# A change to a kernel

A Trainium2 kernel in raw Bass. Each change is traced through the code before it is run; then its result is given, and at the end why.

## The inputs

The reference program's inputs, by name, type and shape:

~~~text
x: float32 [16, 64, 512]
ctx_4096: float32 [16, 64, 512]
pos_BxS2: int32 [16, 64]
mask_BxSxS2_ik0: int32 [16, 64, 64]
L0_attn_w_attn: float32 [512, 1536]
L0_attn_b_attn: float32 [1536]
L0_attn_w_proj: float32 [512, 512]
L0_attn_b_proj: float32 [512]
L0_xattn_Wq: float32 [512, 4096]
L0_xattn_Wk: float32 [512, 1024]
L0_xattn_Wv: float32 [512, 1024]
L0_xattn_Wo: float32 [4096, 512]
L0_ffn_base_W: float32 [512, 512]
L0_ffn_router_W: float32 [8, 512]
L0_ffn_lora_A: float32 [8, 512, 16]
L0_ffn_lora_B: float32 [8, 16, 512]
L1_attn_wq: float32 [4096, 512]
L1_attn_wk: float32 [1024, 512]
L1_attn_wv: float32 [1024, 512]
L1_attn_wo: float32 [512, 4096]
L1_xattn_Wq: float32 [512, 512]
L1_xattn_bq: float32 [512]
L1_xattn_Wk: float32 [512, 512]
L1_xattn_bk: float32 [512]
L1_ffn_gate_q: int32 [1376, 512]
L1_ffn_gate_scale: float32 [1376]
L1_ffn_gate_A: float32 [512, 32]
L1_ffn_gate_B: float32 [32, 1376]
L1_ffn_up_q: int32 [1376, 512]
L1_ffn_up_scale: float32 [1376]
L1_ffn_up_A: float32 [512, 32]
L1_ffn_up_B: float32 [32, 1376]
L1_ffn_down_q: int32 [512, 1376]
L1_ffn_down_scale: float32 [512]
L1_ffn_down_A: float32 [1376, 32]
L1_ffn_down_B: float32 [32, 512]
~~~

## The kernel

This version passes the check below. Parts that the changes do not touch are left out, as marked.

~~~python
import math
from contextlib import ExitStack
import concourse.bass as bass
import numpy as np
from concourse import mybir
F32 = mybir.dt.float32
F32R = mybir.dt.float32r
I32 = mybir.dt.int32
U32 = mybir.dt.uint32
ALU = mybir.AluOpType
ACT = mybir.ActivationFunctionType
AXX = mybir.AxisListType.X
P = 128
B, S, D = 16, 64, 512
TOK = B * S
NT = TOK // P
KC = D // P
HALF = TOK // 2
NH, HD = 32, 128
KVH = 8
GROUP = NH // KVH
NPAIR = KVH // 2
A_HD = D // NH
WINDOW = S + TOK + S
EXPERTS, RANK = 8, 16
INNER, LR_RANK = 1376, 32
NI = -(-INNER // P)
EPS = 1e-5
OFF = -3.0e38
ROPE_ROWS = 512
BLK = 1024
FB = 512
NRAW = 2
def f32(ap):
    return ap.bitcast(F32)
def build_program(nc, io):
    ctx = ExitStack()
    def sb(stack, name, shape, dt=F32):
        return stack.enter_context(nc.sbuf_tensor("sb_" + name, shape, dt))
    def sem(name):
        return ctx.enter_context(nc.semaphore(name))
    xtok = sb(ctx, "xtok", [P, NT, D])
    xT = [sb(ctx, f"xT{i}", [P, KC, TOK], F32R) for i in range(2)]
    ident = sb(ctx, "ident", [P, P])
    zero = sb(ctx, "zero", [P, 1])
    raw = [sb(ctx, f"raw{i}", [P, BLK]) for i in range(NRAW)]
    bankA = [ctx.enter_context(nc.psum_tensor(f"bankA{i}", [P, 512], F32)) for i in range(2)]
    bankT = [ctx.enter_context(nc.psum_tensor(f"bankT{i}", [P, 512], F32)) for i in range(2)]
    bankY = [ctx.enter_context(nc.psum_tensor(f"bankY{i}", [P, 512], F32)) for i in range(2)]
    bankO = ctx.enter_context(nc.psum_tensor("bankO", [P, 2, 512], F32))
    raw_of = {phase: [sem(f"{phase}_raw{i}") for i in range(NRAW)] for phase in "AGCEF"}
    def load_ahead(sp, w_low, blocks, w_raw, sources):
        sp.wait_ge(w_low, blocks)
        for i, (dst, src) in enumerate(sources):
            sp.dma_start(dst, src).then_inc(w_raw[i], 16)
    def group_sources(first):
        return [(raw[i][:], io["w_attn"][first * 10 + i]) for i in range(NRAW)]
    def high_part(dst, src):
        return nc.gpsimd.tensor_tensor(dst, src, zero[0:src.shape[0]].to_broadcast([src.shape[0], src.shape[1]]), ALU.add)
    def product(out, pairs, start=True, stop=True):
        for i, (lhs, rhs) in enumerate(pairs):
            last = nc.tensor.matmul(out, lhs, rhs, start=start and i == 0, stop=stop and i == len(pairs) - 1)
        return last
    def three(lhs, rhs):
        return [(lhs[0], rhs[0]), (lhs[0], rhs[1]), (lhs[1], rhs[0])]
    def window(kt, b, *lead):
# ... lines 67 to 73 stand in the diff
    epsilon = sb(ctx, "ln_epsilon", [P, 1])
    LN_GROUPS = [(0, 4), (4, 6), (6, 8)]
    ln_banks = [bankT[0], bankT[1], bankA[0], bankA[1], bankY[0], bankY[1], bankT[0], bankT[1]]
    EARLY = range(4)
    def ln_roots(act, n, g):
# ... lines 79 to 97 stand in the diff
        nc.vector.bn_stats(stats[:, t, :], xtok[:, t, :]).then_inc(ln_stat, 1)
        dve.wait_ge(ln_stat, n * NT + t + 1)
        nc.vector.bn_aggr(moments[:, t, :], stats[:, t, :]).then_inc(ln_mean, 1)
        g = {5 - early: 0, 6: 1, 7: 2}.get(t)
        if g is not None:
            part = slice(*LN_GROUPS[g])
            dve.wait_ge(ln_sqrt, n * len(LN_GROUPS) + g + 1)
# ... lines 105 to 110 stand in the diff
    def ln_low_parts(dve, n, tiles=range(NT)):
        for t in tiles:
            dve.wait_ge(ln_high, n * NT + t + 1)
            nc.vector.tensor_tensor(xT[1][:, :, t * P:(t + 1) * P], ln_banks[t][:].rearrange("p (k c) -> p k c", k=KC),
                                    f32(xT[0][:, :, t * P:(t + 1) * P]), ALU.subtract).then_inc(ln_low, 1)
    def ln_high_parts(act, n, tiles=range(NT)):
        for t in tiles:
            act.wait_ge(ln_tr, n * NT + t + 1)
            nc.scalar.activation(xT[0][:, :, t * P:(t + 1) * P],
                                 ln_banks[t][:].rearrange("p (k c) -> p k c", k=KC), ACT.Copy).then_inc(ln_high, 1)
    def ln_tensor(pe, n, tiles=range(4, NT)):
        for t in tiles:
            wait_normalised(pe, n, t)
            if t >= 6:
                pe.wait_ge(ln_low, n * NT + t - 5)
            for k in range(KC):
                done = nc.tensor.transpose(ln_banks[t][:, k * P:(k + 1) * P], xtok[:, t, k * P:(k + 1) * P], ident[:])
            done.then_inc(ln_tr, 1)
    raw_small = [raw[0][:, i * FB:(i + 1) * FB] for i in range(NRAW)]
    def store(sp, n):
        for t in range(NT):
            wait_normalised(sp, n, t)
            sp.dma_start(io["out"][:, t, :], xtok[:, t, :]).then_inc(out_done, 16)
        sp.wait_ge(out_done, NT * 16)
    cmem = ExitStack()
    cT = [sb(cmem, f"cT{i}", [P, KC, TOK], F32R) for i in range(2)]
    def softmax_stages(tag):
        return {k: sem(f"{tag}_{k}") for k in ("masked", "max", "sub", "exp", "sum", "inv", "prob")}
    def in_turns(*steps):
        steps = [s for s in steps if s]
        while steps:
            steps = [s for s in steps if next(s, steps) is not steps]
    UNITS = KC * NT
    HEADS = NH // KC
    LAST_CHUNK = UNITS - NT
    AHEAD = 3
    v_raw = [sem(f"A_vraw{k}") for k in range(KC)]; w_raw = raw_of["A"]
    w_high = sem("A_whigh"); w_low = sem("A_wlow"); zeroed = sem("A_zeroed"); v_zero = sem("A_vzero")
    in_xT = [sem(f"A_inxT{k}") for k in range(KC)]; in_high = sem("A_inhigh"); in_low = sem("A_inlow"); in_tok = sem("A_intok")
    clamped = sem("A_clamped"); gathered = sem("A_gathered"); small = sem("A_small"); pbias = sem("A_pbias"); pones = sem("A_pones")
    a_ready = sem("A_aready"); v_early = sem("A_vearly"); v_late = sem("A_vlate"); first = sem("A_first")
    k_moved = sem("A_kmoved"); k_done = sem("A_kdone"); q_done = sem("A_qdone")
    s_ready = sem("A_sready"); st = softmax_stages("A")
    t_ready = sem("A_tready"); pt_done = sem("A_ptdone"); o_ready = sem("A_oready"); o_done = sem("A_odone")
    e_high = sem("A_ehigh"); e_low = sem("A_elow"); o_high = sem("A_ohigh"); o_low = sem("A_olow")
    y_ready = sem("A_yready"); y_done = sem("A_ydone")
    with ExitStack() as mem:
        with ExitStack() as early:
            table_rows = sb(early, "table_rows", [P, NT, 2 * P])
        wqk = [sb(mem, f"Awqk{i}", [P, 2, KC, P], F32R) for i in range(2)]
        wbig = [sb(mem, f"Awbig{i}", [P, KC, D], F32R) for i in range(2)]
        V = sb(mem, "AV", [P, KC, B, P])
        with ExitStack() as early:
            rawx = sb(early, "rawx", [P, KC, TOK])
            rawv = sb(early, "rawv", [P, KC, D])
        kd = [sb(mem, f"Akd{h}", [P, NT, 4, S]) for h in range(2)]
        oS = [[sb(mem, f"AoS{i}{p}", [P, KC, P], F32R) for p in range(2)] for i in range(3)]
        qz = [sb(mem, f"Aqz{h}", [P, KC, 4, S]) for h in range(2)]
        kt = sb(mem, "Akt", [P, KC, 2, S])
        first_o = sb(mem, "AfirstO", [P, NT, P])
        alibi = sb(mem, "Aalibi", [P, KC, D])
        bqk = sb(mem, "Abqk", [P, 2, KC]); bv = sb(mem, "Abv", [P, KC]); ones = sb(mem, "Aones", [96, P], F32R); bp = sb(mem, "Abp", [96, D], F32R)
        pos = sb(mem, "Apos", [P, NT], I32); row = sb(mem, "Arow", [P, NT], U32)
        own = sb(mem, "Aown", [P, 4])
        sc = [sb(mem, f"Asc{i}", [P, HEADS, S]) for i in range(3)]
        bpr = sc[2][:].rearrange("p j k -> p (j k)")
        pt = [sb(mem, f"Apt{i}", [P, D]) for i in range(2)]
        mx = sb(mem, "Amx", [P, 2, HEADS]); sm = sb(mem, "Asm", [P, 2, HEADS]); ri = sb(mem, "Ari", [P, 2, HEADS])
        kqbank = [bankY[0][:], bankY[1][:], bankO[:, 0, :], bankO[:, 1, :]]
        LOW, HIGH = slice(0, S), slice(S, P)
        flat = lambda ws: [w[:].rearrange("p k n -> p (k n)") for w in ws]
        order = [("qk", 0), ("qk", 1)] + [("v", k) for k in range(KC)] + [("c", 0), ("c", 1), ("qk", 2), ("qk", 3), ("c", 2), ("p", 0), ("p", 1)]
        order += [("qk", 4), ("qk", 5), ("c", 3), ("qk", 6), ("qk", 7)]
# ... lines 184 to 199 left out
        def v_drained(engine, t):
            engine.wait_ge(v_late if t >= 4 else v_early, 4 * (t % 4 + 1))
        with nc.Block() as block:
            @block.sync
            def _(sp):
# ... lines 205 to 230 left out
                sp.dma_start(xtok[:], io["x_tok"]).then_inc(in_tok, 16)
# ... lines 232 to 270 left out
            def _(pe):
# ... lines 272 to 312 left out
                def attend(n):
# ... lines 314 to 322 left out
                    elif n >= 2:
# ... lines 324 to 374 left out
            def _(act):
# ... lines 376 to 385 left out
                def keys(c, h):
# ... lines 387 to 390 left out
                    nc.scalar.activation(kt[LOW], src[LOW], ACT.Identity, bias=bqk[LOW, 1, c:c + 1]).then_inc(k_moved, 1)
                    for e in range(2):
                        nc.scalar.activation(kt[HIGH, :, e, :], src[HIGH, :, 1 - e, :], ACT.Identity, bias=bqk[HIGH, 1, c:c + 1]).then_inc(k_moved, 1)
                def keys_by_head(c, h):
# ... lines 395 to 397 left out
                    for j in range(4):
                        nc.scalar.activation(kd[h][:, :, j, :], kt[:].rearrange("p r e s -> p (r e) s"), ACT.Copy, scale=own[:, j:j + 1]).then_inc(k_done, 1)
                def queries(c, h):
# ... lines 401 to 404 left out
                    nc.scalar.activation(qz[h][LOW, :, 0:4:3, :], src[LOW], ACT.Identity, bias=bqk[LOW, 0, c:c + 1]).then_inc(q_done, 1)
                    for e in range(2):
                        nc.scalar.activation(qz[h][HIGH, :, 2 - e, :], src[HIGH, :, e, :], ACT.Identity, bias=bqk[HIGH, 0, c:c + 1]).then_inc(q_done, 1)
# ... lines 408 to 411 left out
                def move(n):
# ... lines 413 to 415 left out
                    if n < LAST_CHUNK:
                        nc.scalar.activation(V[:, c - 1, t, :] if c else first_o[:, t, :], src, ACT.Identity, bias=bv[:, c:c + 1]).then_inc(o_done, 1)
                    else:
                        if t >= 3:
                            act.wait_ge(y_ready, t - 2)
                        nc.scalar.activation(oS[t % 3][0][:, c, :], src, ACT.Identity, bias=bv[:, c:c + 1]).then_inc(o_high, 1)
# ... lines 422 to 427 left out
                def weights_high(x):
# ... lines 429 to 435 left out
                    elif kind == "p" and i == 0:
# ... lines 437 to 453 left out
                for n in range(UNITS):
# ... lines 455 to 460 left out
                    if n == UNITS - 2:
                        ln_roots(act, 0, 0)
# ... lines 463 to 474 left out
                ln_rest(act, 0)
            @block.vector
            def _(dve):
# ... lines 478 to 487 left out
                def front(n):
# ... lines 489 to 492 left out
                    elif n == 2:
                        dve.wait_ge(pbias, 3)
                    nc.vector.scalar_tensor_tensor(s3.rearrange("p j k -> p (j k)"), bankA[n % 2][:], 1.0 / A_HD, alibi[:, n // NT, :], ALU.mult, ALU.add).then_inc(st["masked"], 1)
# ... lines 496 to 501 left out
                def back(n):
                    s3 = sc[n % 3][:]
                    dve.wait_ge(st["exp"], n + 1)
                    nc.vector.tensor_reduce(sm[:, n % 2, :], s3, AXX, ALU.add).then_inc(st["sum"], 1)
# ... lines 506 to 510 left out
                    nc.vector.tensor_tensor(s3, s3, ri[:, n % 2, :].unsqueeze(2).to_broadcast([P, HEADS, S]), ALU.mult).then_inc(st["prob"], 1)
# ... lines 512 to 517 left out
                def low_last(t):
                    dve.wait_ge(o_high, t + 1)
                    nc.vector.scalar_tensor_tensor(oS[t % 3][1][:, KC - 1, :], bankO[:, t % 2, 0:P], bv[:, KC - 1:KC], f32(oS[t % 3][0][:, KC - 1, :]),
                                                   ALU.add, ALU.subtract).then_inc(o_low, 1)
                    dve.wait_ge(o_low, t + 1)
                def residual(t):
                    dve.wait_ge(y_ready, t + 1)
                    nc.vector.tensor_tensor(xtok[:, t, :], xtok[:, t, :], bankY[t % 2][:], ALU.add).then_inc(y_done, 1)
# ... lines 526 to 600 left out
    group_sems = [raw_of["G"], softmax_stages("G")] + [sem("G_" + name) for name in group_names]
    tabled = sem("G_tabled"); flipped = sem("G_flipped"); bounded = sem("G_bounded"); in_bound = sem("G_inbound")
    def grouped_attention(tag, norm, first, source, rope, following):
# ... lines 604 to 606 left out
        with ExitStack() as mem:
            with ExitStack() as early:
                sb(early, f"{tag}rows", [P, NT, 2 * P])
                mask = sb(early, f"{tag}mask", [P, NT, P], I32); hidden = sb(early, f"{tag}hidden", [P, NT, P])
# ... lines 611 to 616 left out
            V = sb(mem, f"{tag}V", [P, NT, 2 * HD])
# ... lines 618 to 647 left out
            def run(engine, start, turn):
                start(Part(first, START, START_BLOCKS))
                with engine.Fori(first, final) as it:
                    turn(Part(it, TURN, TURN_BLOCKS))
                turn(Part(final, LAST, LAST_BLOCKS))
            with nc.Block() as block:
# ... lines 654 to 680 left out
                def _(pe):
# ... lines 682 to 684 left out
                    def flip(*tiles):
                        for t in tiles:
# ... lines 687 to 691 left out
                    def wait_drained(part, x):
# ... lines 693 to 695 left out
                        elif kind == "V":
# ... lines 697 to 699 left out
                    def take(part, x):
# ... lines 701 to 703 left out
                        elif part.order is not START:
# ... lines 705 to 708 left out
                    def project(part, x):
                        bank, (kind, n) = take(part, x), x
                        if part.order is START and not (rope and kind in "KV"):
                            tiles = {"V": max(2 * n + 2, 4), "K": NT // 2 * (n % 2 + 1), "Q": NT // 2 * (n // 4 + 1), "S": NT // 2}[kind]
                            pe.wait_ge(ln_low, norm * NT + tiles)
# ... lines 714 to 720 left out
                        elif kind == "Q":
# ... lines 722 to 725 left out
                        elif kind == "V":
# ... lines 727 to 765 left out
                    def start(part):
                        if rope:
                            pe.wait_ge(gathered, 16 * NT)
                        for x in START:
                            if rope and x == ("V", 0):
                                pe.wait_ge(ln_low, norm * NT + 4)
# ... lines 772 to 774 left out
                    def turn(part):
                        for u in range(SLOTS):
# ... lines 777 to 786 left out
                            elif not rope and u % NT >= 2:
# ... lines 788 to 811 left out
                def _(act):
# ... lines 813 to 828 left out
                    def exp(part, u):
                        act.wait_ge(st["sub"], part.unit(u) + 1)
                        flat = sc[u % 4][:].rearrange("p a b k -> p (a b k)")
                        nc.scalar.activation(flat, flat, ACT.Exp, scale=HD ** -0.5).then_inc(st["exp"], 1)
                    def weights_high(part, name):
# ... lines 834 to 838 left out
                        elif name in ("o1", "o3"):
# ... lines 840 to 845 left out
                    def start(part):
                        for x in START:
                            if x[0] == "V":
                                values(part, x[1])
                            elif x[0] == "S":
# ... lines 851 to 855 left out
                    def turn(part):
                        for u in range(SLOTS):
# ... lines 858 to 878 left out
                            elif units:
# ... lines 880 to 882 left out
                            if part.final and u == SLOTS - 1:
                                ln_roots(act, norm + 1, 0)
# ... lines 885 to 890 left out
                            if part.final and u == SLOTS - 1:
                                ln_rest(act, norm + 1)
                    run(act, start, turn)
                @block.vector
                def _(dve):
# ... lines 896 to 900 left out
                    if rope:
                        def to_table(*tiles):
                            for t in tiles:
# ... lines 904 to 906 left out
                        nc.vector.tensor_scalar(hidden[:], mask[:], 0, -1.0e9 * HD ** 0.5, ALU.is_equal, ALU.mult).then_inc(bounded, 1)
                        to_table(2, 3)
                        nc.vector.tensor_scalar(bound[:], mask[:], 0, -OFF, ALU.not_equal, ALU.mult).then_inc(bounded, 1)
                        to_table(4, 5)
                        dve.wait_ge(bounded, 2)
                        nc.vector.tensor_tensor(bound[:], bound[:], hidden[:], ALU.add).then_inc(bounded, 1)
# ... lines 913 to 915 left out
                    def rotate(part, *banks):
                        for x in banks:
# ... lines 918 to 920 left out
                            nc.vector.tensor_tensor(to, bankA[part.buffer(x)][:].rearrange("p (b s) -> p b s", s=S),
                                                    table[:, 0, half].rearrange("p (b s) -> p b s", s=S), ALU.mult).then_inc(roped, 1)
                            nc.vector.tensor_tensor(b[:], b[:], table[:, 1, half], ALU.mult).then_inc(turned, 1)
# ... lines 924 to 926 left out
                            nc.vector.tensor_tensor(to, to, b[:].rearrange("p (b s) -> p b s", s=S), ALU.add).then_inc(qk_done, 1)
# ... lines 928 to 940 left out
                    def back(part, u):
                        s4 = sc[u % 4][:].rearrange("p a b k -> p (a b) k")
                        dve.wait_ge(st["exp"], part.unit(u) + 1)
                        nc.vector.tensor_reduce(sm[:, u % 2, :], s4, AXX, ALU.add).then_inc(st["sum"], 1)
# ... lines 945 to 949 left out
                        nc.vector.tensor_tensor(s4, s4, ri[:, u % 2, :].unsqueeze(2).to_broadcast([P, 4, S]), ALU.mult).then_inc(st["prob"], 1)
                    def residual(part, u):
                        t = u % NT
                        dve.wait_ge(y_ready, part.unit(u) + 1)
                        nc.vector.tensor_tensor(xtok[:, t, :], xtok[:, t, :], bankY[u % 2][:], ALU.add).then_inc(y_done, 1)
# ... lines 955 to 970 left out
                    def turn(part):
                        for u in range(SLOTS):
# ... lines 973 to 986 left out
                            elif units:
# ... lines 988 to 1014 left out
    w_raw = raw_of["C"]; w_high = sem("C_whigh"); w_low = sem("C_wlow")
    small = sem("C_small"); a_ready = sem("C_aready"); a_done = sem("C_adone"); route = sem("C_route"); route_exp = sem("C_rexp")
    t_ready = sem("C_tready"); m_high = sem("C_mhigh"); m_low = sem("C_mlow"); y_ready = sem("C_yready"); y_done = sem("C_ydone")
    ER = EXPERTS * RANK
    with ExitStack() as mem:
        war = [sb(mem, f"Cwar{i}", [P, KC, 256], F32R) for i in range(2)]
        wb = [sb(mem, f"Cwb{i}", [P, KC, D], F32R) for i in range(2)]
        wup = [sb(mem, f"Cwup{i}", [P, D], F32R) for i in range(2)]
        mid = sb(mem, "Cmid", [P, NT, ER]); lg = sb(mem, "Clg", [P, NT, EXPERTS])
        earlier = sb(mem, "Cearlier", [P, EXPERTS, EXPERTS])
        top = sb(mem, "Ctop", [P, NT]); pr = sb(mem, "Cpr", [P, NT, EXPERTS]); gate = sb(mem, "Cgate", [P, NT, EXPERTS])
        above = sb(mem, "Cabove", [P, NT, EXPERTS, EXPERTS]); ties = sb(mem, "Cties", [P, NT, EXPERTS, EXPERTS])
        mT = [sb(mem, f"CmT{i}", [P, TOK], F32R) for i in range(2)]
        ybank = [bankY[0][:], bankY[1][:], bankO[:, 0, :], bankO[:, 1, :]]
        flat = lambda pair: [w[:].rearrange("p k n -> p (k n)") for w in pair]
        blocks = [(io["war"], P, BLK, flat(war))]
        blocks += [(io["wb"][:, i * BLK:(i + 1) * BLK], P, BLK, [w[:, i * BLK:(i + 1) * BLK] for w in flat(wb)]) for i in range(2)]
        blocks += [(io["wup"], P, D, [w[:] for w in wup])]
        with nc.Block() as block:
            @block.sync
            def _(sp):
                sp.dma_start(earlier[:], io["earlier"]).then_inc(small, 16)
                block_loader(sp, blocks, raw, w_raw, w_low)
                load_ahead(sp, w_low, len(blocks), raw_of["G"], group_sources(NPAIR))
            @block.gpsimd
            def _(pool):
                for n, (_, rows, cols, dst) in enumerate(blocks):
                    split_block(pool, n, rows, cols, dst, raw, w_raw, w_high, w_low)
            @block.tensor
            def _(pe):
                tok = lambda t: slice(t * P, (t + 1) * P)
                ln_tensor(pe, 1)
                pe.wait_ge(w_low, 1)
                for t in range(NT):
                    pe.wait_ge(ln_low, NT + max(t + 1, 4))
                    if t >= 2:
                        pe.wait_ge(a_done, 2 * (t - 1))
                    product(bankA[t % 2][:, 0:256], [x for k in range(KC) for x in three([s[:, k, tok(t)] for s in xT], [w[:, k, :] for w in war])]).then_inc(a_ready, 1)
                def dense(t):
                    if t >= 4:
                        pe.wait_ge(y_done, t - 3)
                    product(ybank[t % 4], [x for k in range(KC) for x in three([s[:, k, tok(t)] for s in xT], [w[:, k, :] for w in wb])], stop=False)
                def experts(t):
                    product(ybank[t % 4], three([m[:, tok(t)] for m in mT], [w[:] for w in wup]), start=False).then_inc(y_ready, 1)
                pe.wait_ge(w_low, 3)
                for t in range(4):
                    dense(t)
                pe.wait_ge(w_low, 4)
                pe.wait_ge(route, 15)
                for t in range(NT):
                    done = nc.tensor.transpose(bankT[t // 4][:, t % 4 * P:(t % 4 + 1) * P], mid[:, t, :], ident[:])
                    if t % 4 == 3:
                        done.then_inc(t_ready, 1)
                pe.wait_ge(m_low, 1)
                experts(0)
                experts(1)
                for t in range(4, NT):
                    dense(t)
                    if t == 6:
                        pe.wait_ge(m_low, 2)
                    experts(t - 2)
                experts(NT - 2)
                experts(NT - 1)
                ln_tensor(pe, 2, EARLY)
            @block.scalar
            def _(act):
                ln_high_parts(act, 1)
                for t in range(NT):
                    act.wait_ge(a_ready, t + 1)
                    nc.scalar.activation(mid[:, t, :], bankA[t % 2][:, 0:ER], ACT.Copy).then_inc(a_done, 1)
                    nc.scalar.activation(lg[:, t, :], bankA[t % 2][:, ER:ER + EXPERTS], ACT.Copy).then_inc(a_done, 1)
                act.wait_ge(route, 2)
                nc.scalar.activation(pr[:].rearrange("p t e -> p (t e)"), pr[:].rearrange("p t e -> p (t e)"), ACT.Exp).then_inc(route_exp, 1)
                for h in range(2):
# ... lines 1089 to 1095 stand in the diff
                dve.wait_ge(y_done, t + 1)
                ln_follow(dve, 2, t, early=1)
            @block.vector
            def _(dve):
                ln_low_parts(dve, 1)
                wide = lambda v: v[:].unsqueeze(2).to_broadcast([P, NT, EXPERTS])
                pairs = [P, NT, EXPERTS, EXPERTS]
                steps = [0]
                def step(ins):
                    ins.then_inc(route, 1)
                    steps[0] += 1
                    dve.wait_ge(route, steps[0])
                dve.wait_ge(a_done, 2 * NT)
                dve.wait_ge(small, 16)
                step(nc.vector.tensor_reduce(top[:], lg[:], AXX, ALU.max))
                nc.vector.tensor_tensor(pr[:], lg[:], wide(top), ALU.subtract).then_inc(route, 1)
                steps[0] += 1
                dve.wait_ge(route_exp, 1)
                step(nc.vector.tensor_reduce(top[:], pr[:], AXX, ALU.add))
                step(nc.vector.reciprocal(top[:], top[:]))
                step(nc.vector.tensor_tensor(pr[:], pr[:], wide(top), ALU.mult))
                other, own = pr[:].unsqueeze(2).to_broadcast(pairs), pr[:].unsqueeze(3).to_broadcast(pairs)
                step(nc.vector.tensor_tensor(above[:], other, own, ALU.is_gt))
                step(nc.vector.tensor_tensor(ties[:], other, own, ALU.is_equal))
                step(nc.vector.tensor_tensor(ties[:].rearrange("p t a b -> p t (a b)"), ties[:].rearrange("p t a b -> p t (a b)"),
                                             earlier[:].rearrange("p a b -> p (a b)").unsqueeze(1).to_broadcast([P, NT, EXPERTS * EXPERTS]), ALU.mult))
                step(nc.vector.tensor_tensor(above[:], above[:], ties[:], ALU.add))
                step(nc.vector.tensor_reduce(gate[:].rearrange("p t e -> p (t e)"), above[:].rearrange("p t a b -> p (t a) b"), AXX, ALU.add))
                step(nc.vector.scalar_tensor_tensor(gate[:], gate[:], 2.0, pr[:], ALU.is_lt, ALU.mult))
                step(nc.vector.tensor_reduce(top[:], gate[:], AXX, ALU.add))
                step(nc.vector.reciprocal(top[:], top[:]))
                step(nc.vector.scalar_tensor_tensor(gate[:], gate[:], 2.0, wide(top), ALU.mult, ALU.mult))
                nc.vector.tensor_tensor(mid[:].rearrange("p t (e r) -> p t e r", e=EXPERTS), mid[:].rearrange("p t (e r) -> p t e r", e=EXPERTS),
                                        gate[:].unsqueeze(3).to_broadcast([P, NT, EXPERTS, RANK]), ALU.mult).then_inc(route, 1)
                for h in range(2):
                    dve.wait_ge(m_high, h + 1)
                    nc.vector.tensor_tensor(mT[1][:, h * HALF:(h + 1) * HALF], bankT[h][:], f32(mT[0][:, h * HALF:(h + 1) * HALF]), ALU.subtract).then_inc(m_low, 1)
                for t in range(NT):
                    add(dve, t)
    grouped_attention("D", 2, NPAIR, xT, False, (raw_of["E"], [(raw[i][:], io["wk2"][:, i * BLK:(i + 1) * BLK]) for i in range(NRAW)]))
    w_raw = raw_of["E"]; w_high = sem("E_whigh"); w_low = sem("E_wlow")
    small = sem("E_small"); a_ready = sem("E_aready"); q_done = sem("E_qdone"); s_ready = sem("E_sready"); st = softmax_stages("E")
    t_ready = sem("E_tready"); p_high = sem("E_phigh"); p_low = sem("E_plow"); y_ready = sem("E_yready"); y_done = sem("E_ydone")
    with ExitStack() as mem:
        w2 = [[sb(mem, f"Ew{a}{i}", [P, KC, KC, P], F32R) for i in range(2)] for a in range(2)]
        ft = [sb(mem, f"Eft{i}", [P, NT, D], F32R) for i in range(2)]
        qk = [sb(mem, f"Eqk{a}", [P, KC, TOK]) for a in range(2)]
        bias = sb(mem, "Ebias", [P, 2, KC]); same = sb(mem, "Esame", [P, P])
        sc = [sb(mem, f"Esc{i}", [P, 2, P]) for i in range(4)]
        pT = [sb(mem, f"EpT{i}", [P, NT, P], F32R) for i in range(2)]
        mx = sb(mem, "Emx", [P, 4, 2]); sm = sb(mem, "Esm", [P, 4, 2])
        PIECES = [(a, m, h) for h in range(2) for a in (1, 0) for m in range(KC)]
        blocks = []
        for a, name in ((1, "wk2"), (0, "wq2")):
            fl = [w[:].rearrange("p m k n -> p (m k n)") for w in w2[a]]
            blocks += [(io[name][:, i * BLK:(i + 1) * BLK], P, BLK, [f[:, i * BLK:(i + 1) * BLK] for f in fl]) for i in range(2)]
        blocks += [(io["ctx_tok"][:, i * BLK:(i + 1) * BLK], P, BLK, [f[:].rearrange("p t n -> p (t n)")[:, i * BLK:(i + 1) * BLK] for f in ft]) for i in range(4)]
        with nc.Block() as block:
            @block.sync
            def _(sp):
                sp.dma_start(bias[:], io["bias2"]).then_inc(small, 16)
                sp.dma_start(same[:], io["same"]).then_inc(small, 16)
                block_loader(sp, blocks, raw, w_raw, w_low)
                load_ahead(sp, w_low, len(blocks), raw_of["F"], [(raw_small[0][:, 0:KC * 2 * LR_RANK], io["a_gu"]), (raw_small[1], io["q_gu"][0, 0].bitcast(F32))])
            @block.gpsimd
            def _(pool):
                for n, (_, rows, cols, dst) in enumerate(blocks):
                    split_block(pool, n, rows, cols, dst, raw, w_raw, w_high, w_low)
            @block.tensor
            def _(pe):
                def pieces(*numbers):
                    for n in numbers:
                        a, m, h = PIECES[n]
                        if h == 0 and m % 2 == 0:
                            pe.wait_ge(w_low, 2 * (1 - a) + m // 2 + 1)
                        if n < 2:
                            pe.wait_ge(ln_low, 3 * NT + 3 + n)
                        if a == 0:
                            pe.wait_ge(ln_low, 3 * NT + NT // 2 * (h + 1))
# ... lines 1175 to 1177 left out
                        product(bankA[n % 2][:], [x for k in range(KC) for x in three([w[:, m, k, :] for w in w2[a]], [s[:, k, cols] for s in (xT, cT)[a]])]).then_inc(a_ready, 1)
                def scores(u):
                    pe.wait_ge(q_done, 8 * (u // 2 + 1))
                    if u >= 2:
                        pe.wait_ge(st["masked"], u - 1)
                    for j in range(2):
                        tok = slice((2 * u + j) * P, (2 * u + j + 1) * P)
                        done = product(bankO[:, u % 2, j * P:(j + 1) * P], [(qk[0][:, m, tok], qk[1][:, m, tok]) for m in range(KC)])
                    done.then_inc(s_ready, 1)
                def flip(u):
                    pe.wait_ge(st["prob"], u + 1)
                    if u >= 2:
                        pe.wait_ge(p_low, u - 1)
                    for j in range(2):
                        done = nc.tensor.transpose(bankT[u % 2][:, j * P:(j + 1) * P], sc[u][:, j, :], ident[:])
                    done.then_inc(t_ready, 1)
                def attend(*tiles):
                    for t in tiles:
                        if t == 0:
                            pe.wait_ge(w_low, 8)
                        pe.wait_ge(p_low, t // 2 + 1)
                        if t >= 2:
                            pe.wait_ge(y_done, t - 1)
                        product(bankY[t % 2][:], three([p[:, t, :] for p in pT], [f[:, t, :] for f in ft])).then_inc(y_ready, 1)
                ln_tensor(pe, 3)
                pieces(0, 1, 2, 3, 4, 5, 6, 7, 8)
                scores(0)
                pieces(9)
                scores(1)
                pieces(10)
                flip(0)
                pieces(11)
                flip(1)
                pieces(12)
                attend(0, 1)
                pieces(13)
                attend(2)
                pieces(14, 15)
                attend(3)
                scores(2)
                scores(3)
                flip(2)
                attend(4)
                flip(3)
                attend(5, 6, 7)
                ln_tensor(pe, 4, EARLY)
            @block.scalar
            def _(act):
                def pieces(*numbers):
                    for n in numbers:
                        a, m, h = PIECES[n]
                        act.wait_ge(a_ready, n + 1)
                        nc.scalar.activation(qk[a][:, m, h * HALF:(h + 1) * HALF], bankA[n % 2][:], ACT.Identity, bias=bias[:, a, m:m + 1]).then_inc(q_done, 1)
                def exp(u):
                    act.wait_ge(st["sub"], u + 1)
                    for j in range(2):
                        done = nc.scalar.activation(sc[u][:, j, :], sc[u][:, j, :], ACT.Exp, bias=mx[:, u, j:j + 1], scale=D ** -0.5, accum_out=sm[:, u, j:j + 1])
                    done.then_inc(st["exp"], 1)
                def high(u):
                    act.wait_ge(t_ready, u + 1)
                    nc.scalar.activation(pT[0][:, 2 * u:2 * u + 2, :].rearrange("p t k -> p (t k)"), bankT[u % 2][:, 0:2 * P], ACT.Copy).then_inc(p_high, 1)
                ln_high_parts(act, 3)
                act.wait_ge(small, 32)
                pieces(0, 1, 2, 3, 4, 5, 6, 7, 8)
                exp(0)
                pieces(9)
                exp(1)
                pieces(10)
                high(0)
                pieces(11)
                high(1)
                pieces(12, 13, 14, 15)
                exp(2)
                high(2)
# ... lines 1252 to 1258 stand in the diff
                    dve.wait_ge(s_ready, u + 1)
                    nc.vector.tensor_tensor(sc[u][:], bankO[:, u % 2, 0:2 * P].rearrange("p (t k) -> p t k", t=2), same[:].unsqueeze(1).to_broadcast([P, 2, P]), ALU.min).then_inc(st["masked"], 1)
                    dve.wait_ge(st["masked"], u + 1)
                    nc.vector.tensor_reduce(mx[:, u, :], sc[u][:], AXX, ALU.max).then_inc(st["max"], 1)
                    dve.wait_ge(st["max"], u + 1)
                    nc.vector.tensor_scalar(mx[:, u, :], mx[:, u, :], -D ** -0.5, None, ALU.mult).then_inc(st["sub"], 1)
                def back(u):
                    dve.wait_ge(st["exp"], u + 1)
                    nc.vector.reciprocal(sm[:, u, :], sm[:, u, :]).then_inc(st["inv"], 1)
                    dve.wait_ge(st["inv"], u + 1)
                    nc.vector.tensor_tensor(sc[u][:], sc[u][:], sm[:, u, :].unsqueeze(2).to_broadcast([P, 2, P]), ALU.mult).then_inc(st["prob"], 1)
                def low(u):
                    dve.wait_ge(p_high, u + 1)
                    part = [p[:, 2 * u:2 * u + 2, :].rearrange("p t k -> p (t k)") for p in pT]
                    nc.vector.tensor_tensor(part[1], bankT[u % 2][:, 0:2 * P], f32(part[0]), ALU.subtract).then_inc(p_low, 1)
                def residual(*tiles):
                    for t in tiles:
                        dve.wait_ge(y_ready, t + 1)
                        nc.vector.tensor_tensor(xtok[:, t, :], xtok[:, t, :], bankY[t % 2][:], ALU.add).then_inc(y_done, 1)
                        dve.wait_ge(y_done, t + 1)
                        ln_follow(dve, 4, t, early=1)
                ln_low_parts(dve, 3)
                dve.wait_ge(small, 32)
                front(0)
                back(0)
                front(1)
                back(1)
                low(0)
                low(1)
                residual(0, 1, 2, 3)
                front(2)
                back(2)
                front(3)
                low(2)
                back(3)
                residual(4)
                low(3)
                residual(5, 6, 7)
    cmem.close()
    ZERO, STEP, LR = 7.5, 0.005, 0.02
    w_raw = raw_of["F"]; w_high = sem("F_whigh"); w_low = sem("F_wlow")
    small = sem("F_small"); lr_ready = sem("F_lrready"); lr_high = sem("F_lrhigh"); lr_low = sem("F_lrlow")
    gu_ready = sem("F_guready"); scaled = sem("F_scaled"); g_sum = sem("F_gsum"); u_sum = sem("F_usum"); act_done = sem("F_act")
    d_moved = sem("F_dmoved"); d_sum = sem("F_dsum"); h_done = sem("F_h"); h_high = sem("F_hhigh"); h_low = sem("F_hlow"); d_ready = sem("F_dready")
    y_ready = sem("F_yready"); y_scaled = sem("F_yscaled"); y_sum = sem("F_ysum"); y_done = sem("F_ydone")
    NU = NI * 2
    with ExitStack() as mem:
        wgu = [[sb(mem, f"Fwgu{i}{a}", [P, KC, P], F32R) for a in range(2)] for i in range(2)]
        wd = sb(mem, "Fwd", [P, NI, D], F32R)
        a_gu = [sb(mem, f"Fagu{i}", [P, KC, 2 * LR_RANK], F32R) for i in range(2)]
        b_gu = sb(mem, "Fbgu", [3 * LR_RANK, NI, 2, P], F32R)
        a_d = sb(mem, "Fad", [P, NI, 2, LR_RANK], F32R)
        b_d = sb(mem, "Fbd", [3 * LR_RANK, D], F32R)
        stack = [sb(mem, f"Fstack{i}", [3 * LR_RANK, TOK], F32R) for i in range(2)]
        hT = [sb(mem, f"FhT{i}", [P, NI, TOK], F32R) for i in range(2)]
        gs = [raw[1][:, i * HALF:(i + 1) * HALF] for i in range(2)]
        us = [sb(mem, f"Fus{i}", [P, HALF]) for i in range(2)]
        scale = sb(mem, "Fscale", [P, 2, NI]); dscale = sb(mem, "Fdscale", [P, D])
        bgu_flat = b_gu[:].rearrange("p i a n -> p (i a n)")
        blocks = [(io["a_gu"], P, KC * 2 * LR_RANK, "split", [w[:].rearrange("p k n -> p (k n)") for w in a_gu], None)]
        chunk_at = []
        for i in range(NI):
            for a in range(2):
                blocks.append((io["q_gu"][i, a].bitcast(F32), P, FB, "levels", wgu[i % 2][a][:].rearrange("p k n -> p (k n)"), i))
            if i % 2 == 0:
                cols = slice(i * 2 * P, min(i + 2, NI) * 2 * P)
                blocks.append((io["b_gu"][:, cols], 3 * LR_RANK, cols.stop - cols.start, "stack", bgu_flat[:, cols], None))
            chunk_at.append(len(blocks))
        first_d = len(blocks)
        blocks.append((io["a_d"], P, NI * LR_RANK, "pairs", [a_d[:, :, i, :] for i in range(2)], None))
        blocks.append((io["b_d"], 3 * LR_RANK, D, "stack", b_d[:], None))
        blocks += [(io["q_d"][i].bitcast(F32), P, FB, "levels", wd[:, i, :], None) for i in range(NI)]
        sets = [(bankA[0][:], bankA[1][:], bankY[0][:], bankY[1][:]), (bankT[0][:], bankT[1][:], bankO[:, 0, :], bankO[:, 1, :])]
        with nc.Block() as block:
            @block.sync
            def _(sp):
                sp.dma_start(scale[:], io["gu_scale"]).then_inc(small, 16)
# ... lines 1336 to 1339 left out
            def _(pool):
                for n, (_, rows, cols, kind, dst, i) in enumerate(blocks):
# ... lines 1342 to 1344 left out
                    elif kind == "pairs":
                        wide = src.rearrange("p (k n) -> p k n", n=LR_RANK)
                        pool.wait_ge(w_raw[n % 2], 16 * (n // 2 + 1))
                        nc.gpsimd.tensor_tensor(dst[0], wide, zero[:].unsqueeze(2).to_broadcast([P, NI, LR_RANK]), ALU.add).then_inc(w_high, 1)
                        pool.wait_ge(w_high, n + 1)
                        nc.gpsimd.tensor_tensor(dst[1], wide, f32(dst[0]), ALU.subtract).then_inc(w_low, 1)
                    elif kind == "stack":
# ... lines 1352 to 1357 left out
                    else:
# ... lines 1359 to 1361 left out
                        nc.gpsimd.tensor_scalar(dst, src.bitcast(I32), -ZERO, 1.0, ALU.add, ALU.mult).then_inc(w_low, 1)
                        pool.sem_inc(w_high, 1)
            @block.tensor
            def _(pe):
                ln_tensor(pe, 4)
                pe.wait_ge(w_low, 1)
                for h in range(2):
                    cols = slice(h * HALF, (h + 1) * HALF)
                    pe.wait_ge(ln_low, 4 * NT + NT // 2 * (h + 1))
# ... lines 1371 to 1408 left out
            def _(act):
                ln_high_parts(act, 4)
                act.wait_ge(small, 34)
                for h in range(2):
                    cols = slice(h * HALF, (h + 1) * HALF)
                    act.wait_ge(lr_ready, h + 1)
                    for dst, src in ((stack[0][R0, cols], R0), (stack[0][R2, cols], R0), (stack[1][R1, cols], R1), (stack[1][R2, cols], R1)):
                        nc.scalar.activation(dst, bankO[src, h, :], ACT.Copy, scale=LR).then_inc(lr_high, 1)
                for n in range(NU):
# ... lines 1418 to 1421 left out
                    nc.scalar.activation(gs[h], sets[h][0], ACT.Copy, scale=scale[:, 0, i:i + 1]).then_inc(scaled, 1)
# ... lines 1423 to 1430 left out
                for h in range(2):
                    cols = slice(h * HALF, (h + 1) * HALF)
                    act.wait_ge(d_ready, h + 1)
                    nc.scalar.activation(us[h][R0, :], bankA[h][R1, :], ACT.Copy, scale=LR).then_inc(d_moved, 1)
# ... lines 1435 to 1439 left out
                ln_roots(act, 5, 0)
                ln_rest(act, 5)
            @block.vector
            def _(dve):
                ln_low_parts(dve, 4)
                dve.wait_ge(small, 32)
                nc.vector.tensor_scalar(scale[:], scale[:], STEP, None, ALU.mult).then_inc(small, 1)
                nc.vector.tensor_scalar(dscale[:], dscale[:], STEP, None, ALU.mult).then_inc(small, 1)
                dve.wait_ge(small, 34)
                for h in range(2):
                    cols = slice(h * HALF, (h + 1) * HALF)
                    dve.wait_ge(lr_high, 4 * h + 4)
                    nc.vector.scalar_tensor_tensor(stack[0][R1, cols], bankO[R0, h, :], LR, f32(stack[0][R0, cols]), ALU.mult, ALU.subtract).then_inc(lr_low, 1)
                    nc.vector.scalar_tensor_tensor(stack[1][R0, cols], bankO[R1, h, :], LR, f32(stack[1][R1, cols]), ALU.mult, ALU.subtract).then_inc(lr_low, 1)
                for n in range(NU):
                    i, h = n // 2, n % 2
                    dve.wait_ge(scaled, 2 * n + 1)
                    nc.vector.tensor_tensor(gs[h], gs[h], sets[h][2], ALU.add).then_inc(g_sum, 1)
                    dve.wait_ge(scaled, 2 * n + 2)
                    nc.vector.scalar_tensor_tensor(us[h][:], sets[h][1], scale[:, 1, i:i + 1], us[h][:], ALU.mult, ALU.add).then_inc(u_sum, 1)
                    dve.wait_ge(u_sum, n + 1)
                    dve.wait_ge(act_done, n + 1)
                    nc.vector.tensor_tensor(us[h][:], us[h][:], gs[h], ALU.mult).then_inc(h_done, 1)
# ... lines 1463 to 1465 left out
                for h in range(2):
                    cols = slice(h * HALF, (h + 1) * HALF)
                    dve.wait_ge(d_moved, h + 1)
                    nc.vector.scalar_tensor_tensor(us[h][R0, :], bankA[h][R0, :], LR, us[h][R0, :], ALU.mult, ALU.add).then_inc(d_sum, 1)
# ... lines 1470 to 1473 left out
                for t in range(NT):
                    dve.wait_ge(y_ready, t + 1)
                    nc.vector.tensor_tensor(gs[t % 2], bankY[t % 2][:], dscale[:], ALU.mult).then_inc(y_scaled, 1)
                    dve.wait_ge(y_scaled, t + 1)
                    nc.vector.tensor_tensor(gs[t % 2], gs[t % 2], bankT[t % 2][:], ALU.add).then_inc(y_sum, 1)
                    dve.wait_ge(y_sum, t + 1)
                    nc.vector.tensor_tensor(xtok[:, t, :], xtok[:, t, :], gs[t % 2], ALU.add).then_inc(y_done, 1)
# ... lines 1481 to 1483 left out
def layouts(i):
# ... lines 1485 to 1502 left out
    bias = np.where(rel[None] <= 0, slopes[:, None, None] * rel[None].astype(np.float32), np.float32(OFF)).astype(np.float32)
    local = np.arange(4)[None, None] + 4 * (np.arange(2)[:, None, None] != np.arange(2)[None, :, None])
    heads = 8 * np.arange(KC)[None, :, None, None] + local[:, None]
    a["alibi"] = bias[heads].transpose(0, 4, 1, 2, 3, 5).reshape(P, KC, D)
# ... lines 1507 to 1567 left out
~~~

## The check

Each version is built for the chip and then run in the instruction-level simulator with its race detector on. The run must end, and the outputs must be finite and agree with the reference within bounds. A version can fail by a data race, a semaphore race, a deadlock, NaN or inf, wrong values, a read of memory that it has not written, or a refusal by the build. The simulator fills memory that was never written with NaN and refuses most reads of bytes that still belong to an earlier tile.

## Change 1, to the kernel above

~~~diff
--- before.py
+++ after.py
@@ -67,7 +67,7 @@
         at = S + b * S - (S if b % 2 == 0 else 0)
         return kt[(*lead, slice(at, at + P))]
     ln_stat = sem("ln_stat"); ln_mean = sem("ln_mean"); ln_sqrt = sem("ln_sqrt"); ln_rstd = sem("ln_rstd"); ln_offset = sem("ln_offset")
-    ln_norm = sem("ln_norm"); ln_last = sem("ln_last"); ln_tr = sem("ln_tr"); ln_high = sem("ln_high"); ln_low = sem("ln_low"); out_done = sem("out_done")
+    ln_norm = sem("ln_norm"); ln_last = sem("ln_last"); ln_mid = sem("ln_mid"); ln_tr = sem("ln_tr"); ln_high = sem("ln_high"); ln_low = sem("ln_low"); out_done = sem("out_done")
     stats = sb(ctx, "ln_stats", [P, NT, 6])
     moments = sb(ctx, "ln_moments", [P, NT, 2])
     rstd = sb(ctx, "ln_rstd", [P, NT]); offset = sb(ctx, "ln_offset", [P, NT])
@@ -79,19 +79,26 @@
         first, end = LN_GROUPS[g]
         act.wait_ge(ln_mean, n * NT + end)
         nc.scalar.activation(rstd[:, first:end], moments[:, first:end, 1], ACT.Sqrt, bias=epsilon[:]).then_inc(ln_sqrt, 1)
-    def ln_scale(act, n, g):
-        act.wait_ge(ln_offset, n * len(LN_GROUPS) + g + 1)
-        for t in range(LN_GROUPS[g][0], min(LN_GROUPS[g][1], NT - 1)):
-            nc.scalar.activation(xtok[:, t, :], xtok[:, t, :], ACT.Identity, bias=offset[:, t:t + 1], scale=rstd[:, t:t + 1]).then_inc(ln_norm, 1)
-    def ln_rest(act, n):
-        ln_scale(act, n, 0)
-        ln_roots(act, n, 1)
-        ln_scale(act, n, 1)
+    def ln_scale(act, n, tiles, groups):
+        act.wait_ge(ln_offset, n * len(LN_GROUPS) + groups)
+        for t in tiles:
+            nc.scalar.activation(xtok[:, t, :], xtok[:, t, :], ACT.Identity, bias=offset[:, t:t + 1], scale=rstd[:, t:t + 1]).then_inc(ln_mid if t == 4 else ln_norm, 1)
+    def ln_rest(act, n, early=0):
+        if early:
+            ln_scale(act, n, range(4), 1)
+            ln_roots(act, n, 1)
+            ln_scale(act, n, (4, 5), 2)
+        else:
+            ln_roots(act, n, 1)
+            ln_scale(act, n, range(4), 1)
+            ln_scale(act, n, (5,), 2)
         ln_roots(act, n, 2)
-        ln_scale(act, n, 2)
+        ln_scale(act, n, (6,), 3)
     def wait_normalised(engine, n, t):
-        if t < NT - 1:
-            engine.wait_ge(ln_norm, n * (NT - 1) + t + 1)
+        if t == 4:
+            engine.wait_ge(ln_mid, n + 1)
+        elif t < NT - 1:
+            engine.wait_ge(ln_norm, n * (NT - 2) + t + (t < 4))
         else:
             engine.wait_ge(ln_last, n + 1)
     def ln_follow(dve, n, t, early=0):
@@ -105,6 +112,9 @@
             nc.vector.reciprocal(rstd[:, part], rstd[:, part]).then_inc(ln_rstd, 1)
             dve.wait_ge(ln_rstd, n * len(LN_GROUPS) + g + 1)
             nc.vector.scalar_tensor_tensor(offset[:, part], moments[:, part, 0], -1.0, rstd[:, part], ALU.mult, ALU.mult).then_inc(ln_offset, 1)
+        if g == 1 and not early:
+            dve.wait_ge(ln_offset, n * len(LN_GROUPS) + 2)
+            nc.vector.tensor_scalar(xtok[:, 4, :], xtok[:, 4, :], rstd[:, 4:5], offset[:, 4:5], ALU.mult, ALU.add).then_inc(ln_mid, 1)
         if t == NT - 1:
             dve.wait_ge(ln_offset, (n + 1) * len(LN_GROUPS))
             nc.vector.tensor_scalar(xtok[:, t, :], xtok[:, t, :], rstd[:, t:t + 1], offset[:, t:t + 1], ALU.mult, ALU.add).then_inc(ln_last, 1)
@@ -1089,7 +1099,7 @@
                     act.wait_ge(t_ready, h + 1)
                     nc.scalar.activation(mT[0][:, h * HALF:(h + 1) * HALF], bankT[h][:], ACT.Copy).then_inc(m_high, 1)
                 ln_roots(act, 2, 0)
-                ln_rest(act, 2)
+                ln_rest(act, 2, early=1)
             def add(dve, t):
                 dve.wait_ge(y_ready, t + 1)
                 nc.vector.tensor_tensor(xtok[:, t, :], xtok[:, t, :], ybank[t % 4], ALU.add).then_inc(y_done, 1)
@@ -1252,7 +1262,7 @@
                 exp(3)
                 high(3)
                 ln_roots(act, 4, 0)
-                ln_rest(act, 4)
+                ln_rest(act, 4, early=1)
             @block.vector
             def _(dve):
                 def front(u):
~~~

### Trace

1. The diff, hunk by hunk.
 - Semaphores: `ln_mid` is added.
 - `ln_scale` takes `tiles` and a count `groups`; tile 4 increments `ln_mid`, the others `ln_norm`. It touches `xtok`, `offset` and `rstd`.
 - `ln_rest` gains `early=0`. With early it scales 0..3, takes root 1, then scales 4 and 5. Without early it takes root 1, then scales 0..3 and 5. Both end with root 2 and tile 6.
 - `wait_normalised` uses `ln_mid` for tile 4 and a stride of NT - 2 on `ln_norm`.
 - `ln_follow` gains a vector `tensor_scalar` on `xtok[:, 4, :]` when g == 1 and not early.
 - Phases C and E call `ln_rest` with `early=1`.

2. Do the `ln_norm` counts match the new formula? In both branches the increments come in tile order 0, 1, 2, 3, 5, 6, six per norm, and NT - 2 = 6. Tile 0 waits for 6n + 0 + 1, tile 3 for 6n + 4, tile 5 for 6n + 5 + 0 and tile 6 for 6n + 6. For n = 2 these are 13, 16, 17 and 18, where the increments of that norm run from 13 to 18. All come from the scalar engine, so one producer feeds the semaphore. Tile 7 keeps `ln_last`. The numbering closes.

3. Is `ln_mid` incremented exactly once per norm? In C (n = 2) and E (n = 4) the printed calls are `ln_follow(dve, 2, t, early=1)` and `ln_follow(dve, 4, t, early=1)`, so `if g == 1 and not early` skips, and the scalar engine runs `ln_scale(act, n, (4, 5), 2)`: one increment. For n = 0, 1, 3, 5 `ln_rest` is called without early, the scalar engine omits tile 4, and the vector engine must do it. The `ln_follow` calls of A, grouped attention and F are in lines left out; whether they use the default cannot be read. If they do, the total is six, and the final `store` at n = 5 waits for `ln_mid` 6, which is reached.

4. Two engines increment `ln_mid`. Can norm 2's increment meet a wait meant for norm 1? The C block opens its tensor stream with `ln_tensor(pe, 1)`, whose tile 4 waits for `ln_mid` >= 2. Norm 2's increment needs `ln_offset` 8, which needs vector statistics made after `dve.wait_ge(y_ready, t + 1)`, which needs tensor products issued after that wait. So the third increment is ordered after the second has been observed. In D, norm 3 likewise follows the tensor consumption of norm 2. The value n + 1 can only be met by increment n.

5. Does moving `ln_roots(act, n, 1)` ahead of the scaling of tiles 0..3 close a cycle? It waits for `ln_mean` 8n + 6. Without early, g 0 belongs to tile 5: the vector engine issues `bn_aggr` for tile 5, giving 8n + 6, and only then waits for `ln_sqrt` 3n + 1. That value comes from `ln_roots(act, n, 0)`, which stands before `ln_rest` and waits for only 8n + 4. Root 1 then gives 3n + 2. The vector engine computes the reciprocal of group 0 and raises `ln_offset` to 3n + 1, and the scalar engine scales 0..3. At tile 6 it waits for `ln_sqrt` 3n + 2, already given. For n = 0: mean 4, sqrt 1, mean 6, sqrt 2, offset 1, offset 2. There is no cycle.

6. Does that early root write race with vector work? The activation writes `rstd[:, 4:6]`, while the vector engine's reciprocal and offset of group 0 use `rstd[:, 0:4]`: disjoint columns. It reads `moments[:, 4:6, 1]`, complete at 8n + 6, while later `bn_aggr` writes columns 6 and 7. The earlier reader of `rstd[:, 4:5]` is the previous norm's tile 4 scaling, whichever engine did it, and its `ln_mid` was consumed by the tensor engine before the products that lead to new statistics. That write is ordered.

7. With early set, does the order hold? In C the vector engine reaches g 0 at tile 4: it waits for `ln_sqrt` 7, then gives `ln_offset` 7. The scalar engine scales 0..3 after `ln_offset` 7, runs root 1 after `ln_mean` 22 (sqrt 8), and scales 4 and 5 after `ln_offset` 8. The vector engine gives offset 8 at tile 6 after sqrt 8. Root 2 waits for mean 24, gives sqrt 9, offset 9 follows, and tile 6 is scaled. E is the same with bases 12 for `ln_sqrt` and `ln_offset` and 32 for `ln_mean`. This is the former order with a split counter.

8. The added vector instruction: `nc.vector.tensor_scalar(xtok[:, 4, :], xtok[:, 4, :], rstd[:, 4:5], offset[:, 4:5], ...)`. Both scalars are fp32 [P, 1], so the shared-dtype rule of the Trainium skill's VectorE page is met, all operands are in SBUF over all 128 partitions, and the identical form serves tile 7. The same page warns that a vector read after a vector write is not made safe by program order. Here `dve.wait_ge(ln_offset, n * len(LN_GROUPS) + 2)` stands directly before it; that count is given by the offset instruction of group 1, itself issued after `ln_rstd` 3n + 2. So both scalars have landed.

9. Is the data operand safe? `xtok[:, 4, :]` was last read by `bn_stats` for tile 4, whose `ln_stat` was waited for before its `bn_aggr`. Its residual write is fenced by `dve.wait_ge(y_done, t + 1)` in C and E; the fences of the other callers are left out, but the residual must already be ordered before `bn_stats` reads it. The write is in place at matching addresses, element on element.

10. Does the scalar engine also touch that tile at the same time? Without early it handles `range(4)`, 5 and 6 only, so while the vector engine writes tile 4 the scalar engine writes tile 5 with `rstd[:, 5:6]` and `offset[:, 5:6]`, both fixed at `ln_offset` 3n + 2. They are different bytes, and reads of neighbouring statistics columns are not writes.

11. Consumers of tile 4: `ln_tensor` and `store` call `wait_normalised`, which now waits for `ln_mid`. The transposes run from 4 to 7; tile 4 goes to bankY[0] and no bank order changes. The next residual write to tile 4 comes after the products that consume the transposed result. Any direct wait on `ln_norm` in lines left out cannot be read.

12. Values: scale then add on the vector engine equals `Identity(rstd * x + offset)` apart from rounding, so the bounds are not threatened. Space does not grow; one semaphore is added to a large set, and the total cannot be formed because some names are left out.

13. Weighing: no printed line leads to a failure. The riskiest new access is the vector write of `xtok[:, 4, :]` with fresh scalars, closed by the `ln_offset` wait before it. The remaining risk is an unseen `ln_follow` caller whose early setting disagrees with `ln_rest`, which would hang on `ln_mid` or count it twice. The forecast is a pass.

Verdict before the run: it passes the check (chance of passing: 88 in 100).

### Result

The version passed the check.

## Why change 1 passed

A near version deadlocked:

~~~text
DeadlockException: Deadlock detected!
simulate(): machine quiescent with 37 timeline(s) still parked — deadlock:
  core 0 I-11947: parked on SemWait { wait: SyncWait { sync_type: semaphore, id: 175, ant_name: Some("G_w_low"), wait_mode: sem_ge_reg, wait_value: None, wait_reg: Some("SP_tmp_6576") }, receive_overhead_ns: 0 }
  core 0 I-6686: parked on SemWait { wait: SyncWait { sync_type: semaphore, id: 117, ant_name: Some("ln_mid"), wait_mode: sem_ge_imm, wait_value: Some(3), wait_reg: None }, receive_overhead_ns: 29 }
[cut]
~~~

From that version to this one:

~~~diff
--- before.py
+++ after.py
@@ -1100,5 +1100,5 @@
                     nc.scalar.activation(mT[0][:, h * HALF:(h + 1) * HALF], bankT[h][:], ACT.Copy).then_inc(m_high, 1)
                 ln_roots(act, 2, 0)
-                ln_rest(act, 2)
+                ln_rest(act, 2, early=1)
             def add(dve, t):
                 dve.wait_ge(y_ready, t + 1)
~~~

The split of tile 4 between two engines could most easily have broken over who raises `ln_mid`. The vector engine does so under `if g == 1 and not early`; the scalar engine does so only through `ln_scale(act, n, (4, 5), 2)`, inside `if early`. In C the vector side calls `ln_follow(dve, 2, t, early=1)`, so the scalar side must be called as `ln_rest(act, 2, early=1)`. Then norm 2 normalises tile 4 once, and `engine.wait_ge(ln_mid, n + 1)` for n = 2 gets its third increment.

The near version differs only in calling `ln_rest(act, 2)` there. The scalar engine then scales tiles 0 to 3, 5 and 6, the vector engine skips tile 4, and no instruction gives norm 2's increment. The message names this: a wait on `ln_mid` with `wait_value: Some(3)`. The parked `G_w_low` wait is likely a consequence, since grouped attention cannot advance past that tile.

The vector instruction's scalars are fresh because `dve.wait_ge(ln_offset, n * len(LN_GROUPS) + 2)` precedes it. The VectorE page of the Trainium skill says program order alone would not make that read safe.

The deciding rule is from the code: both callers of one norm must agree on `early`.

On a chip. No chip run of this version is shown, and a pass in the simulator leaves that open.

The trace in hindsight. The forecast was right. Step 3 decided it: for n = 2 both printed callers carry `early=1`, so exactly one engine raises `ln_mid`. Recounted, norm 2 covers `ln_norm` 13 to 18, `ln_mean` 17 to 24 and `ln_offset` 7 to 9, and the counts that steps 2 and 7 use lie in these ranges.



Step 3 rested on left-out lines for the `ln_follow` calls of A, grouped attention and F; the pass shows in the simulator that those norms also complete, which settles step 13's doubt of a hang there. Step 9 rested on left-out fences and step 11 on left-out waits; the clean race detector run supports both.

To carry over. When a flag decides which of two engines does a piece of work and raises its semaphore, check for every phase that both engines' calls pass the same flag, so that each expected count is raised exactly once.
